# A change to a kernel

A Trainium2 kernel in Tile for eight cores. Each change is traced through the code before it is run; then its result is given, and at the end why.

## The inputs

From the reference program:

~~~python
kernel_name = 'mk_seq_postln_d1_jaxref_r8_6734e9'
~~~

The reference program's inputs, by name, type and shape, before any split over the cores:

~~~text
L0_attn_x: bfloat16 [8, 256, 128]
L0_attn_Wq: bfloat16 [128, 128]
L0_attn_bq: bfloat16 [128]
L0_attn_Wk: bfloat16 [128, 8]
L0_attn_bk: bfloat16 [8]
L0_attn_Wv: bfloat16 [128, 8]
L0_attn_bv: bfloat16 [8]
L0_attn_Wo: bfloat16 [128, 128]
L0_attn_bo: bfloat16 [128]
L0_ffn_g1: bfloat16 [128]
L0_ffn_g2: bfloat16 [128]
L0_ffn_wq: bfloat16 [128, 1024]
L0_ffn_wk: bfloat16 [128, 256]
L0_ffn_wv: bfloat16 [128, 256]
L0_ffn_wo: bfloat16 [1024, 128]
L0_ffn_router_w: bfloat16 [128, 8]
L0_ffn_router_b: bfloat16 [8]
L0_ffn_w1: bfloat16 [8, 128, 256]
L0_ffn_w2: bfloat16 [8, 128, 256]
L0_ffn_w3: bfloat16 [8, 256, 128]
~~~

## The kernel

This version passes the check below. Parts that the changes do not touch are left out, as marked.

~~~python
import numpy as np
import concourse.bass as bass
import concourse.tile as tile
from concourse import mybir
F32 = mybir.dt.float32
F32R = mybir.dt.float32r
BF = mybir.dt.bfloat16
U32 = mybir.dt.uint32
ALU = mybir.AluOpType
ACTF = mybir.ActivationFunctionType
AX = mybir.AxisListType
def input_shard_spec():
    return {"L0_attn_x": (("core_a", "core_b", "hbm"), None, None)}
def _tables():
    t = np.arange(256, dtype=np.float32)
    fr = (1.0 / 10000.0 ** (np.arange(0, 8, 2, dtype=np.float32) / np.float32(8))).astype(np.float32)
    ang = (t[:, None] * fr[None, :]).astype(np.float32)
    s1, c1 = np.sin(ang), np.cos(ang)
    C1 = np.concatenate([c1, -c1], 1).reshape(2, 128, 8).transpose(1, 0, 2).reshape(128, 16)
    S1 = np.concatenate([s1, s1], 1).reshape(2, 128, 8).transpose(1, 0, 2).reshape(128, 16)
    th = (10000.0 ** (-np.arange(0, 64, 2, dtype=np.float32) / 64)).astype(np.float32)
    tk = np.outer(t, th).astype(np.float32)
    c2, s2 = np.cos(tk).T, np.sin(tk).T
    C2 = np.concatenate([c2, c2, c2, c2], 0)
    S2 = np.concatenate([-s2, s2, -s2, s2], 0)
    iota = np.tile(np.arange(8, dtype=np.float32)[None], (128, 1))
    return np.ascontiguousarray(np.concatenate([C1, S1, iota], 1).astype(np.float32)), np.ascontiguousarray(
        np.concatenate([C2, S2], 1).astype(np.float32)
    )
def kernel(tc, ins, outs):
    nc = tc.nc
    out = outs[0]
    A = {k[8:]: v for k, v in ins.items() if k.startswith("L0_attn_")}
    Fi = {k[7:]: v for k, v in ins.items() if k.startswith("L0_ffn_")}
    smallc, ropec = _tables()
    smallc_d = nc.inline_tensor(smallc, name="smallc")
    ropec_d = nc.inline_tensor(ropec, name="ropec")
    rmask_d = nc.inline_tensor(np.tril(np.ones((8, 8), np.float32), -1), name="rmask")
    from contextlib import ExitStack
    PE, ACT, DVE, POOL = mybir.EngineType.PE, mybir.EngineType.Activation, mybir.EngineType.DVE, mybir.EngineType.Pool
    NV = 96
    with ExitStack() as es:
        cp = es.enter_context(tc.sbuf_pool(name="const", bufs=1))
        wk_ = es.enter_context(tc.sbuf_pool(name="work", bufs=1))
        ppool = es.enter_context(tc.sbuf_pool(name="pp", bufs=4))
        psS = es.enter_context(tc.psum_pool(name="psS", bufs=2))
        psm = es.enter_context(tc.psum_pool(name="psm", bufs=1))
        def bank(i, shape, dt=F32, name="sm"):
            return psm.tile(shape, dt, tag="b%d" % i, name="%s_b%d" % (name, i))
        es.enter_context(tc.manual_schedule(engines={PE, ACT, DVE, POOL}))
        warmt = cp.tile([128, 512], BF, name="warmt")
        nc.vector.memset(warmt[:], 0.0)
        wps = bank(3, [128, 512], name="warm")
        def warm(n, cols=512):
            for _ in range(n):
                nc.tensor.matmul(wps[:, 0:cols], lhsT=warmt[:, 0:128], rhs=warmt[:, 0:cols], start=True, stop=True)
        x_sb = cp.tile([128, 2, 128], BF, name="x_sb")
        nc.sync.dma_start(out=x_sb[:], in_=A["x"].rearrange("o (q p) c -> p (o q) c", p=128))
        wall = cp.tile([128, 144], BF, name="wall")
        ball = cp.tile([1, 144], BF, name="ball")
        nc.scalar.dma_start(out=wall[:, 0:128], in_=A["Wq"][:, :])
        nc.sync.dma_start(out=wall[:, 128:136], in_=A["Wk"][:, :])
        nc.scalar.dma_start(out=wall[:, 136:144], in_=A["Wv"][:, :])
        nc.gpsimd.dma_start(out=ball[:, 0:128], in_=A["bq"][:].unsqueeze(0))
        nc.gpsimd.dma_start(out=ball[:, 128:136], in_=A["bk"][:].unsqueeze(0))
        nc.gpsimd.dma_start(out=ball[:, 136:144], in_=A["bv"][:].unsqueeze(0))
        sc_sb = cp.tile([128, 40], F32, name="sc_sb")
        nc.sync.dma_start(out=sc_sb[:], in_=smallc_d[:, :])
        C1 = sc_sb[:, 0:16].rearrange("p (q d) -> p q d", q=2)
        S1 = sc_sb[:, 16:32].rearrange("p (q d) -> p q d", q=2)
        iota = sc_sb[:, 32:40]
        wo1 = cp.tile([128, 128], BF, name="wo1")
        nc.sync.dma_start(out=wo1[:], in_=A["Wo"][:, :])
        bob = cp.tile([128, 128], BF, name="bob")
        nc.sync.dma_start(out=bob[:], in_=A["bo"][:].partition_broadcast(128))
        g1 = cp.tile([128, 1], BF, name="g1")
        nc.sync.dma_start(out=g1[:], in_=Fi["g1"][:].unsqueeze(1))
        wk2 = cp.tile([128, 256], BF, name="wk2")
        nc.sync.dma_start(out=wk2[:], in_=Fi["wk"][:, :])
        wq2 = cp.tile([128, 1024], BF, name="wq2")
        nc.sync.dma_start(out=wq2[:], in_=Fi["wq"][:, :])
        tab2 = cp.tile([128, 2, 256], F32, name="tab2")
        nc.sync.dma_start(out=tab2[:], in_=ropec_d[:, :].rearrange("p (a t) -> p a t", a=2))
        wv2 = cp.tile([128, 256], BF, name="wv2")
        nc.sync.dma_start(out=wv2[:], in_=Fi["wv"][:, :])
        wo2 = cp.tile([128, 8, 128], BF, name="wo2")
        nc.sync.dma_start(out=wo2[:], in_=Fi["wo"].rearrange("(k p) d -> p k d", p=128))
        g2 = cp.tile([128, 1], BF, name="g2")
        nc.sync.dma_start(out=g2[:], in_=Fi["g2"][:].unsqueeze(1))
        g2b = cp.tile([128, 128], BF, name="g2b")
        nc.sync.dma_start(out=g2b[:], in_=Fi["g2"][:].partition_broadcast(128))
        rw_b = cp.tile([128, 8], BF, name="rw_b")
        nc.sync.dma_start(out=rw_b[:], in_=Fi["router_w"][:, :])
        rbb = cp.tile([128, 8], BF, name="rbb")
        nc.sync.dma_start(out=rbb[:], in_=Fi["router_b"][:].partition_broadcast(128))
        pid = nc.sync.partition_id()
        rmask = cp.tile([1, 8], F32, name="rmask_sb")
        nc.sync.dma_start(out=rmask[:], in_=rmask_d[bass.ds(pid, 1), :])
        w1 = cp.tile([128, 8, 256], BF, name="w1")
        nc.sync.dma_start(out=w1[:], in_=Fi["w1"].rearrange("e d h -> d e h"))
        w2 = cp.tile([128, 8, 256], BF, name="w2")
        nc.sync.dma_start(out=w2[:], in_=Fi["w2"].rearrange("e d h -> d e h"))
        w3 = cp.tile([128, 8, 2, 128], BF, name="w3")
        nc.sync.dma_start(out=w3[:], in_=Fi["w3"].rearrange("e (c p) d -> p e c d", p=128))
        idf = cp.tile([128, 128], F32, name="idf")
        idb = cp.tile([128, 128], BF, name="idb")
        onesb = cp.tile([128, 128], BF, name="onesb")
        nc.vector.memset(onesb[:], 1.0)
# ... lines 109 to 114 stand in the diff
        nc.gpsimd.affine_select(out=ustr[:], in_=onesb[:], pattern=[[1, 128]], compare_op=ALU.is_gt, fill=0.0, base=0, channel_multiplier=-1)
        vst = wk_.tile([128, 2, NV], F32R, name="vst")
        vf = wk_.tile([128, 2, 8], F32, name="vf")
        nc.vector.memset(vst[:, :, 18:NV].bitcast(F32), 0.0)
        nc.vector.memset(vst[:, :, 16:18].bitcast(F32), 1.0)
        warm(6)
        xT = wk_.tile([128, 2, 128], BF, name="xT")
        pt = bank(0, [128, 2, 128], BF)
        for q in range(2):
            nc.tensor.transpose(pt[:, q, :], x_sb[:, q, :], idb[:])
        nc.vector.tensor_copy(xT[:], pt[:])
        R = wk_.tile([128, 2, 17, 8], F32, name="R")
        Rb = wk_.tile([128, 2, 17, 8], F32, name="Rb")
        pq = bank(1, [128, 2, 144])
        for q in range(2):
            nc.tensor.matmul(pq[:, q, :], lhsT=xT[:, q, :], rhs=wall[:], start=True, stop=False)
            nc.tensor.matmul(pq[:, q, :], lhsT=onesb[0:1, :], rhs=ball[:], start=False, stop=True)
        warm(4)
        qk = pq[:, :, 0:136].rearrange("p q (h d) -> p q h d", d=8)
        nc.scalar.copy(vf[:], pq[:, :, 136:144])
        nc.vector.tensor_tensor(out=R[:], in0=qk, in1=C1.unsqueeze(2).to_broadcast([128, 2, 17, 8]), op=ALU.mult)
        for a in range(2):
            nc.vector.tensor_tensor(out=Rb[:, :, :, 4 * a : 4 * a + 4], in0=qk[:, :, :, 4 - 4 * a : 8 - 4 * a], in1=S1[:, :, 0:4].unsqueeze(2).to_broadcast([128, 2, 17, 4]), op=ALU.mult)
        nc.vector.tensor_add(R[:], R[:], Rb[:])
        Q32 = wk_.tile([128, 2, 16, 4, 8], BF, name="Q32")
        K32 = wk_.tile([128, 2, 4, 4, 8], BF, name="K32")
        rq = [R[:, q, 0:16, :].unsqueeze(2).to_broadcast([128, 16, 2, 8]) for q in range(2)]
        rk = R[:, :, 16, :].unsqueeze(2).to_broadcast([128, 2, 8, 8])
        kv = K32[:].rearrange("p q c (b a) d -> p q (c b) a d", a=2)
        for q in range(2):
            nc.scalar.copy(Q32[:, q, :, 0:2, :], rq[q])
        nc.vector.tensor_copy(kv[:, :, :, 0, :], rk)
        nc.vector.tensor_tensor(out=kv[:, :, :, 1, :], in0=rk, in1=kv[:, :, :, 0, :], op=ALU.subtract)
        QT = wk_.tile([128, 4, 2, 128], BF, name="QT")
        KT = wk_.tile([128, 2, 128], BF, name="KT")
        pk = bank(0, [128, 2, 128], BF)
        for q in range(2):
            nc.tensor.transpose(pk[:, q, :], K32[:, q].rearrange("p c a d -> p (c a d)"), idb[:])
        for q in range(2):
            nc.vector.tensor_tensor(out=Q32[:, q, :, 2:4, :], in0=rq[q], in1=Q32[:, q, :, 0:2, :], op=ALU.subtract)
        nc.scalar.copy(KT[:], pk[:])
        nc.vector.tensor_copy(vst[:, :, 0:8], vf[:])
        nc.vector.tensor_tensor(out=vst[:, :, 8:16], in0=vf[:], in1=vst[:, :, 0:8].bitcast(F32), op=ALU.subtract)
        pqt = bank(1, [128, 4, 2, 128], BF)
        for j in range(4):
            for q in range(2):
                nc.tensor.transpose(pqt[:, j, q, :], Q32[:, q, 4 * j : 4 * j + 4].rearrange("p h a d -> p (h a d)"), idb[:])
        nc.vector.tensor_copy(QT[:, 0:1], pqt[:, 0:1])
        nc.scalar.copy(QT[:, 1:2], pqt[:, 1:2])
        nc.vector.tensor_copy(QT[:, 2:3], pqt[:, 2:3])
        nc.vector.tensor_copy(QT[:, 3:4], pqt[:, 3:4])
        warm(2)
        wq2s = cp.tile([128, 1024], BF, name="wq2s")
        wk2s = cp.tile([128, 256], BF, name="wk2s")
        g1f = cp.tile([128, 1], F32, name="g1f")
        g2f = cp.tile([128, 1], F32, name="g2f")
        xb = wk_.tile([128, 2, 128], F32, name="xb")
        onesf = cp.tile([1, 128], F32, name="onesf")
        mhalf = cp.tile([128, 2, 1], F32, name="mhalf")
        v2h = wk_.tile([128, 2, 4, 66], F32R, name="v2h")
        nc.vector.memset(v2h[:, :, :, 64:66].bitcast(F32), 1.0)
        nc.vector.memset(mhalf[:], -0.5)
        nc.vector.memset(onesf[:], 1.0)
        def swap_copy(eng, dst, src, h, d):
            dv = dst.rearrange("p (h a d) -> p h a d", a=2, d=d)
# ... lines 180 to 362 stand in the diff
        hTh = wk_.tile([128, 2, 128], BF, name="hTh")
        hTl = wk_.tile([128, 2, 128], BF, name="hTl")
        nc.scalar.mul(hTh[:], phs[:], g2f[:])
        st2 = wk_.tile([128, 2, 6], F32, name="st2")
        mv2 = wk_.tile([128, 2, 2], F32, name="mv2")
        for q in range(2):
            nc.vector.bn_stats(st2[:, q, :], h2[:, q, :])
        for q in range(2):
            nc.vector.bn_aggr(mv2[:, q, :], st2[:, q, :])
        ms2 = wk_.tile([128, 2, 1], F32, name="ms2")
        nc.vector.tensor_tensor(out=ms2[:], in0=mv2[:, :, 0:1], in1=mv2[:, :, 0:1], op=ALU.mult)
        nc.vector.scalar_tensor_tensor(out=ms2[:], in0=ms2[:], scalar=1e-6, in1=mv2[:, :, 1:2], op0=ALU.add, op1=ALU.add)
        rsqrt(ms2[:], ms2[:])
        nc.vector.scalar_tensor_tensor(out=hTl[:], in0=phs[:], scalar=g2f[:], in1=hTh[:], op0=ALU.mult, op1=ALU.subtract)
        pl = bank(2, [128, 2, 8], name="pl")
        for q in range(2):
            nc.tensor.matmul(pl[:, q, :], lhsT=hTh[:, q, :], rhs=rw_b[:], start=True, stop=False)
            nc.tensor.matmul(pl[:, q, :], lhsT=hTl[:, q, :], rhs=rw_b[:], start=False, stop=True)
        lg = wk_.tile([128, 2, 8], F32, name="lg")
        for q in range(2):
            nc.vector.scalar_tensor_tensor(out=lg[:, q, :], in0=pl[:, q, :], scalar=ms2[:, q, :], in1=rbb[:], op0=ALU.mult, op1=ALU.add)
        xf = wk_.tile([128, 2, 128], F32, name="xf")
        xfc = wk_.tile([128, 2, 128], BF, name="xfc")
        for q in range(2):
            nc.scalar.mul(xfc[:, q], h2[:, q], ms2[:, q, :])
        top = wk_.tile([128, 2, 8], F32, name="top")
        idx = wk_.tile([128, 2, 8], U32, name="idx")
        for q in range(2):
            nc.vector.max(top[:, q, :], lg[:, q, :])
        for q in range(2):
            nc.vector.max_index(idx[:, q, :], top[:, q, :], lg[:, q, :])
        idxf = wk_.tile([128, 2, 2], F32, name="idxf")
        nc.vector.tensor_copy(idxf[:], idx[:, :, 0:2])
        oh = wk_.tile([128, 2, 2, 8], BF, name="oh")
        iob = iota.unsqueeze(1).unsqueeze(1).to_broadcast([128, 2, 2, 8])
        nc.vector.tensor_tensor(out=oh[:], in0=idxf[:].unsqueeze(3).to_broadcast([128, 2, 2, 8]), in1=iob, op=ALU.is_equal)
        pxf = bank(3, [128, 2, 128], BF, name="pxf")
        for q in range(2):
            nc.tensor.transpose(pxf[:, q, :], xfc[:, q, :], idb[:])
        xfb = wk_.tile([128, 256], BF, name="xfb")
        nc.scalar.mul(xfb[:], pxf[:].rearrange("p q t -> p (q t)"), g2f[:])
        pc = bank(2, [128, 3, 16], name="pc")
        ohf = [oh[:, q].rearrange("p k e -> p (k e)") for q in range(2)]
        nc.tensor.matmul(pc[:, 2, :], lhsT=onesb[:], rhs=ohf[0], start=True, stop=False)
        nc.tensor.matmul(pc[:, 2, :], lhsT=onesb[:], rhs=ohf[1], start=False, stop=True)
        cnt = wk_.tile([1, 16], F32, name="cnt")
        nc.vector.tensor_copy(cnt[:], pc[0:1, 2, :])
        pc2 = bank(0, [128, 2, 16], name="pc2")
        nc.tensor.matmul(pc2[:, 0, :], lhsT=utri[:], rhs=ohf[0], start=True, stop=False)
        nc.tensor.matmul(pc2[:, 0, :], lhsT=ustr[:], rhs=ohf[1], start=False, stop=True)
        nc.tensor.matmul(pc2[:, 1, :], lhsT=utri[:], rhs=ohf[0], start=True, stop=False)
        nc.tensor.matmul(pc2[:, 1, :], lhsT=utri[:], rhs=ohf[1], start=False, stop=True)
        every = wk_.tile([1, 8, 16], F32, name="every")
        with tc.collective(replica_groups=[list(range(8))], shared_outs=[every[:]], sems=1) as cc:
            cc.remote_dma_broadcast_einops(every[:], cnt[:], remote_sem=cc.sems[0], repeat="R p f -> S p R f")
            cc.wait_inc(cc.sems[0], 16, acquire=[every[:]])
        hb = wk_.tile([128, 8, 2, 256], BF, name="hb")
        ysb = wk_.tile([128, 8, 2, 128], BF, name="ysb")
        ubs = {}
        def uw(e):
            pu = psS.tile([128, 2, 512], F32, tag="S", name="U")
            for c in range(2):
                for n, w in enumerate((w1, w2)):
                    nc.tensor.matmul(pu[:, n, 256 * c : 256 * c + 256], lhsT=w[:, e, 128 * c : 128 * c + 128], rhs=xfb[:], start=True, stop=True)
            ub = ppool.tile([128, 512], F32, name="ub", tag="ub")
            nc.scalar.copy(ub[:], pu[:, 0, :])
            nc.vector.tensor_tensor(out=ub[:], in0=ub[:], in1=pu[:, 1, :], op=ALU.mult)
            ubs[e] = ub
        def gel(e):
            nc.scalar.activation(hb[:, e], ubs.pop(e)[:].rearrange("p (c t) -> p c t", c=2), ACTF.Gelu)
        def ym(e):
            yp = bank(1 + 2 * (e % 2), [128, 2, 128], name="yp")
            for q in range(2):
                for c in range(2):
                    nc.tensor.matmul(yp[:, q, :], lhsT=hb[:, e, c, 128 * q : 128 * q + 128], rhs=w3[:, e, c, :], start=(c == 0), stop=(c == 1))
            (nc.vector.tensor_copy if e % 2 else nc.scalar.copy)(ysb[:, e], yp[:])
        loc = wk_.tile([128, 2, 2, 8], F32, name="loc")
        d01 = wk_.tile([128, 2, 1], F32, name="d01")
        sc = wk_.tile([128, 2, 2], F32, name="sc")
        e01 = wk_.tile([128, 2, 1], F32, name="e01")
        acc = wk_.tile([128, 2, 128], F32, name="acc")
        nc.vector.tensor_tensor(out=d01[:], in0=top[:, :, 1:2], in1=top[:, :, 0:1], op=ALU.subtract)
        nc.scalar.activation(e01[:], d01[:], ACTF.Exp)
        uw(0)
        nc.vector.tensor_copy(loc[:], pc2[:].rearrange("p q (k e) -> p q k e", k=2))
        nc.vector.tensor_tensor(out=loc[:, :, 1, :], in0=loc[:, :, 0, :], in1=loc[:, :, 1, :], op=ALU.add)
        nc.vector.tensor_scalar(out=d01[:], in0=e01[:], scalar1=1.0, scalar2=None, op0=ALU.add)
        nc.vector.reciprocal(sc[:, :, 0:1], d01[:])
        nc.vector.tensor_tensor(out=sc[:, :, 1:2], in0=sc[:, :, 0:1], in1=e01[:], op=ALU.mult)
        gel(0)
        uw(1)
        for q in range(2):
            nc.gpsimd.tensor_tensor(out=acc[:, q], in0=x1p[:, q], in1=h2[:, q], op=ALU.add)
# ... lines 456 to 462 left out
        nc.vector.tensor_tensor(out=evm[:], in0=every[:], in1=rmask[:].unsqueeze(2).to_broadcast([1, 8, 16]), op=ALU.mult)
        pre = wk_.tile([1, 2, 8], F32, name="pre")
        nc.vector.reduce_sum(pre[:].rearrange("p k e -> p (k e)"), evm[:].rearrange("p r f -> p f r"), axis=AX.X)
        nc.vector.tensor_tensor(out=pre[:, 1, :], in0=pre[:, 0, :], in1=pre[:, 1, :], op=ALU.add)
        pp = bank(2, [128, 16], name="ppre")
# ... lines 468 to 472 left out
        nc.vector.tensor_tensor(out=pos[:], in0=loc[:].rearrange("p q k e -> p q (k e)"), in1=pp[:].unsqueeze(1).to_broadcast([128, 2, 16]), op=ALU.add)
        em = wk_.tile([128, 2, 2, 8], F32, name="em")
        nc.vector.scalar_tensor_tensor(out=em[:].rearrange("p q k e -> p (q k e)"), in0=pos[:].rearrange("p q f -> p (q f)"), scalar=256.0, in1=oh[:].rearrange("p q k e -> p (q k e)"), op0=ALU.is_lt, op1=ALU.mult)
        emi = wk_.tile([128, 2, 2, 8], F32, name="emi")
        nc.vector.tensor_tensor(out=emi[:], in0=em[:], in1=iob, op=ALU.mult)
        tm = wk_.tile([128, 2, 2], F32, name="tm")
        asg = wk_.tile([128, 2, 2], F32, name="asg")
        nc.vector.reduce_sum(tm[:], em[:], axis=AX.X)
        nc.vector.reduce_sum(asg[:], emi[:], axis=AX.X)
        nc.vector.tensor_tensor(out=tm[:], in0=tm[:], in1=sc[:], op=ALU.mult)
# ... lines 483 to 485 left out
        nc.vector.tensor_tensor(out=wy[:], in0=tm[:, :, 0:1], in1=tm[:, :, 1:2], op=ALU.add)
# ... lines 487 to 490 left out
        for q in range(2):
            nc.vector.tensor_scalar(out=coef[:, q, :], in0=iota, scalar1=mm[:, q, :], scalar2=wy[:, q, :], op0=ALU.is_equal, op1=ALU.mult)
        wx = wk_.tile([128, 2, 1], F32, name="wx")
        nc.vector.tensor_tensor(out=wx[:], in0=sc[:, :, 0:1], in1=sc[:, :, 1:2], op=ALU.add)
        nc.vector.tensor_tensor(out=wx[:], in0=wx[:], in1=wy[:], op=ALU.subtract)
        dg = wk_.tile([128, 2, 8, 128], BF, name="dg")
        idb8 = idb[:].unsqueeze(1).to_broadcast([128, 8, 128])
        nc.gpsimd.tensor_tensor(out=dg[:, 1], in0=idb8, in1=coef[:, 1, :].unsqueeze(2).to_broadcast([128, 8, 128]), op=ALU.mult)
# ... lines 499 to 501 left out
        for q in range(2):
            nc.vector.scalar_tensor_tensor(out=xf[:, q], in0=h2[:, q], scalar=ms2[:, q, :], in1=g2b[:], op0=ALU.mult, op1=ALU.mult)
            nc.vector.scalar_tensor_tensor(out=acc[:, q], in0=xf[:, q], scalar=wx[:, q, :], in1=acc[:, q], op0=ALU.mult, op1=ALU.add)
# ... lines 505 to 507 left out
        nc.vector.tensor_tensor(out=dg[:, 0], in0=idb8, in1=coef[:, 0, :].unsqueeze(2).to_broadcast([128, 8, 128]), op=ALU.mult)
        gel(7)
        ym(6)
        yc = [bank(0, [128, 128], name="yc0"), bank(2, [128, 128], name="yc1")]
# ... lines 512 to 522 left out
        for q in range(2):
            nc.vector.tensor_tensor(out=acc[:, q], in0=acc[:, q], in1=yc[q][:], op=ALU.add)
        for q in range(2):
            nc.vector.bn_stats(st3[:, q, :], acc[:, q, :])
        for q in range(2):
            nc.vector.bn_aggr(mv3[:, q, :], st3[:, q, :])
        nc.vector.tensor_scalar(out=rs3[:], in0=mv3[:, :, 1:2], scalar1=1e-5, scalar2=None, op0=ALU.add)
        rsqrt(rs3[:], rs3[:])
        for q in range(2):
            nc.vector.tensor_scalar(out=fin[:, q], in0=acc[:, q], scalar1=mv3[:, q, 0:1], scalar2=rs3[:, q, :], op0=ALU.subtract, op1=ALU.mult)
        full = wk_.tile([128, 8, 256], BF, name="full")
        finv = fin[:].rearrange("p q d -> p (q d)")
        with tc.collective(replica_groups=[list(range(8))], shared_outs=[full[:]], sems=1) as cc:
            cc.remote_dma_broadcast_einops(full[:], finv, remote_sem=cc.sems[0], repeat="R p f -> S p R f")
            cc.wait_inc(cc.sems[0], 16, acquire=[full[:]])
        nc.sync.dma_start(out=out.rearrange("r (p two) d -> p r (two d)", two=2), in_=full[:])
~~~

## The check

Each version is built for the chip and then run in the instruction-level simulator with its race detector on. The run must end, and the outputs must be finite and agree with the reference within bounds. A version can fail by a data race, a semaphore race, a deadlock, NaN or inf, wrong values, a read of memory that it has not written, or a refusal by the build. The simulator fills memory that was never written with NaN and refuses most reads of bytes that still belong to an earlier tile. Tile gives a tile its slot at its first write; tiles of one tag take their slots in the order in which the code first writes them, while other ready work may be reordered; a deadlock over slots is found when the kernel is built.

## Change 1, to the kernel above

~~~diff
--- before.py
+++ after.py
@@ -109,6 +109,8 @@
         nc.vector.memset(idf[:], 0.0)
         nc.gpsimd.affine_select(out=idb[:], in_=idf[:], pattern=[[-1, 128]], compare_op=ALU.not_equal, fill=1.0, base=0, channel_multiplier=1)
         nc.gpsimd.affine_select(out=idf[:], in_=idf[:], pattern=[[-1, 128]], compare_op=ALU.not_equal, fill=1.0, base=0, channel_multiplier=1)
+        onescol = cp.tile([128, 1], F32, name="onescol")
+        nc.vector.memset(onescol[:], 1.0)
         utri = cp.tile([128, 128], BF, name="utri")
         ustr = cp.tile([128, 128], BF, name="ustr")
         nc.gpsimd.affine_select(out=utri[:], in_=onesb[:], pattern=[[1, 128]], compare_op=ALU.is_ge, fill=0.0, base=0, channel_multiplier=-1)
@@ -180,183 +182,232 @@
             sv = src.rearrange("p (h a d) -> p h a d", a=2, d=d)
             eng.tensor_copy(dv[:, :, 0, :], sv[:, :, 1, :])
             eng.tensor_copy(dv[:, :, 1, :], sv[:, :, 0, :])
-        o1 = wk_.tile([128, 2, 16, 8], F32, name="o1")
-        o1w = wk_.tile([128, 2, 16, 16], F32, name="o1w")
-        po = [bank(2, [128, 512]), bank(0, [128, 512])]
-        def score_chunk(ps, lhs, rhs):
-            for kb, lo, hi in ((0, 0, 256), (1, 256, 384)):
-                for i in range(2):
-                    nc.tensor.matmul(ps[:, i, lo:hi], lhsT=lhs(i, kb), rhs=rhs(i, kb), start=True, stop=True)
-        def exp_mask(ps, scale):
-            P = ppool.tile([128, 2, 384], F32R, name="P", tag="P")
-            nc.scalar.activation(P[:], ps[:, :, 0:384], ACTF.Exp, scale=scale)
-            for b in (0, 256):
-                pv = P[:, :, b : b + 128]
-                nc.gpsimd.affine_select(out=pv, in_=pv.bitcast(F32), pattern=[[0, 2], [1, 128]], compare_op=ALU.is_ge, fill=0.0, base=0, channel_multiplier=-1)
-            return P
-        Ps = {}
-        for s in range(8 + 2):
-            if s >= 2:
-                P = Ps.pop(s - 2)
-                for i in range(2):
-                    h = 2 * (s - 2) + i
-                    o_ = slice(18 * h, 18 * h + NV)
-                    nc.tensor.matmul(po[0][:, o_], lhsT=P[:, i, 0:128], rhs=vst[:, 0, :], start=True, stop=True)
-                    nc.tensor.matmul(po[1][:, o_], lhsT=P[:, i, 128:256], rhs=vst[:, 0, :], start=True, stop=False)
-                    nc.tensor.matmul(po[1][:, o_], lhsT=P[:, i, 256:384], rhs=vst[:, 1, :], start=False, stop=True)
-            if s < 8:
-                ps = psS.tile([128, 2, 512], F32, tag="S", name="S")
-                def lhs(i, kb, s=s):
-                    r = 32 * ((2 * s + i) % 4)
-                    return KT[r : r + 32, kb, :]
-                def rhs(i, kb, s=s):
-                    h = 2 * s + i
-                    r = 32 * (h % 4)
-                    return QT[r : r + 32, h // 4, kb:2, :].rearrange("p q t -> p (q t)")
-                score_chunk(ps, lhs, rhs)
-                Ps[s] = exp_mask(ps, float(1.0 / np.sqrt(8.0)))
-            if s == 2:
-                nc.vector.tensor_copy(g1f[:], g1[:])
-                nc.vector.tensor_copy(g2f[:], g2[:])
-                nc.vector.tensor_tensor(out=xb[:], in0=x_sb[:], in1=bob[:].unsqueeze(1).to_broadcast([128, 2, 128]), op=ALU.add)
-                swap_copy(nc.vector, wk2s[:], wk2[:], 4, 32)
-                swap_copy(nc.vector, wq2s[:], wq2[:], 16, 32)
-        warm(4)
-        rec1 = wk_.tile([128, 2, 16, 1], F32, name="rec1")
-        for q in range(2):
-            pv = po[q][:, 0:288].rearrange("p (h d) -> p h d", d=18)
-            nc.vector.reciprocal(rec1[:, q], pv[:, :, 16:17])
-            nc.vector.tensor_tensor(out=o1w[:, q], in0=pv[:, :, 0:16], in1=rec1[:, q].to_broadcast([128, 16, 16]), op=ALU.mult)
-            nc.vector.tensor_tensor(out=o1[:, q], in0=o1w[:, q, :, 0:8], in1=o1w[:, q, :, 8:16], op=ALU.add)
-        o1h = wk_.tile([128, 2, 128], BF, name="o1h")
-        o1l = wk_.tile([128, 2, 128], BF, name="o1l")
-        h1 = wk_.tile([128, 2, 128], F32, name="h1")
-        pots = [bank(1, [128, 128]), bank(2, [128, 128])]
-        pas = bank(0, [128, 2, 128])
-        for q in range(2):
-            nc.tensor.transpose(pots[q][:], o1[:, q].rearrange("p h d -> p (h d)"), idf[:])
-            nc.scalar.copy(o1h[:, q], pots[q][:])
-            nc.vector.tensor_tensor(out=o1l[:, q], in0=pots[q][:], in1=o1h[:, q], op=ALU.subtract)
-        for q in range(2):
-            nc.tensor.matmul(pas[:, q, :], lhsT=o1h[:, q, :], rhs=wo1[:], start=True, stop=False)
-            nc.tensor.matmul(pas[:, q, :], lhsT=o1l[:, q, :], rhs=wo1[:], start=False, stop=True)
-        warm(6)
         def rsqrt(dst, src):
             nc.gpsimd.tensor_tensor(out=dst, in0=src, in1=mhalf[:], op=ALU.pow)
-        st1 = wk_.tile([128, 2, 6], F32, name="st1")
-        mv1 = wk_.tile([128, 2, 2], F32, name="mv1")
-        nc.vector.tensor_tensor(out=h1[:], in0=pas[:], in1=xb[:], op=ALU.add)
-        for q in range(2):
-            nc.vector.bn_stats(st1[:, q, :], h1[:, q, :])
-        for q in range(2):
-            nc.vector.bn_aggr(mv1[:, q, :], st1[:, q, :])
-        rs1 = wk_.tile([128, 2, 1], F32, name="rs1")
-        ms1 = wk_.tile([128, 2, 1], F32, name="ms1")
-        nc.vector.tensor_scalar(out=ms1[:], in0=mv1[:, :, 1:2], scalar1=1.0 + 1e-6, scalar2=1e-11, op0=ALU.mult, op1=ALU.add)
-        nc.vector.tensor_scalar(out=rs1[:], in0=mv1[:, :, 1:2], scalar1=1e-5, scalar2=None, op0=ALU.add)
-        rsqrt(ms1[:], ms1[:])
-        rsqrt(rs1[:], rs1[:])
-        x1 = wk_.tile([128, 2, 128], F32, name="x1")
-        x1p = wk_.tile([128, 2, 128], F32, name="x1p")
-        xn = wk_.tile([128, 2, 128], F32, name="xn")
-        xnh = wk_.tile([128, 2, 128], BF, name="xnh")
-        xnl = wk_.tile([128, 2, 128], BF, name="xnl")
-        for q in range(2):
-            nc.vector.tensor_scalar(out=xn[:, q], in0=h1[:, q], scalar1=mv1[:, q, 0:1], scalar2=ms1[:, q, :], op0=ALU.subtract, op1=ALU.mult)
-        pxs = [bank(1, [128, 128]), bank(2, [128, 128])]
-        for q in range(2):
-            nc.tensor.transpose(pxs[q][:], xn[:, q, :], idf[:])
-            nc.scalar.mul(xnh[:, q], pxs[q][:], g1f[:])
-            nc.vector.scalar_tensor_tensor(out=xnl[:, q], in0=pxs[q][:], scalar=g1f[:], in1=xnh[:, q], op0=ALU.mult, op1=ALU.subtract)
-        warm(2)
-        xh = xnh[:].rearrange("p q t -> p (q t)")
-        xl = xnl[:].rearrange("p q t -> p (q t)")
-        v2l = wk_.tile([128, 2, 4, 64], BF, name="v2l")
-        v2f = wk_.tile([128, 2, 4, 64], F32, name="v2f")
-        pab = [None]
-        def proj(wp, wsw):
-            pr = bank(0, [128, 2, 256])
-            for a, w in enumerate((wp, wsw)):
-                nc.tensor.matmul(pr[:, a, :], lhsT=w, rhs=xh, start=True, stop=False)
-                nc.tensor.matmul(pr[:, a, :], lhsT=w, rhs=xl, start=False, stop=True)
-            return pr
-        def rope2(pr, dst):
-            ab = ppool.tile([128, 2, 256], F32, name="ab", tag="ab")
-            nc.vector.tensor_tensor(out=ab[:], in0=pr[:], in1=tab2[:], op=ALU.mult)
-            nc.vector.tensor_tensor(out=dst, in0=ab[:, 0, :], in1=ab[:, 1, :], op=ALU.add)
-        def wcols(w, c):
-            return w[:, 128 * c : 128 * c + 128]
-        k2T = wk_.tile([128, 2, 256], F32, name="k2T")
-        q2T = wk_.tile([128, 8, 256], F32, name="q2T")
-        o2 = wk_.tile([128, 2, 16, 64], F32, name="o2")
-        rec2 = wk_.tile([128, 2, 16, 1], F32, name="rec2")
-        oTh = wk_.tile([128, 8, 256], BF, name="oTh")
-        oTl = wk_.tile([128, 8, 256], BF, name="oTl")
-        rope2(proj(wcols(wk2, 0), wcols(wk2s, 0)), k2T[:, 0, :])
-        pv = bank(2, [128, 2, 256])
-        for q in range(2):
-            nc.tensor.matmul(pv[:, q, :], lhsT=xnh[:, q, :], rhs=wv2[:], start=True, stop=False)
-            nc.tensor.matmul(pv[:, q, :], lhsT=xnl[:, q, :], rhs=wv2[:], start=False, stop=True)
-        pvv = pv[:].rearrange("p q (h d) -> p q h d", h=4)
-        nc.scalar.copy(v2h[:, :, :, 0:64], pvv)
-        rope2(proj(wcols(wq2, 0), wcols(wq2s, 0)), q2T[:, 0, :])
-        rope2(proj(wcols(wk2, 1), wcols(wk2s, 1)), k2T[:, 1, :])
-        nc.vector.tensor_tensor(out=v2l[:], in0=pvv, in1=v2h[:, :, :, 0:64].bitcast(F32), op=ALU.subtract)
-        for q in range(2):
-            nc.vector.tensor_scalar(out=x1[:, q], in0=h1[:, q], scalar1=mv1[:, q, 0:1], scalar2=rs1[:, q, :], op0=ALU.subtract, op1=ALU.mult)
-        for q in range(2):
-            for b in range(2):
-                nc.sync.dma_start(out=x1p[64 * q : 64 * q + 64, b, :], in_=x1[b::2, q, :])
-        pacc = bank(3, [128, 2, 128], name="pacc")
-        po2s = {}
-        for s in range(1, 8 + 4):
-            if s < 8:
-                rope2(proj(wcols(wq2, s), wcols(wq2s, s)), q2T[:, s, :])
-            c = s - 1
-            if 0 <= c < 8:
+        tiles = {}
+        def T(shape, dt, name):
+            if name not in tiles:
+                tiles[name] = wk_.tile(shape, dt, name=name)
+            return tiles[name]
+        def attention(safe):
+            o1 = T([128, 2, 16, 8], F32, name="o1")
+            o1w = T([128, 2, 16, 16], F32, name="o1w")
+            po = [bank(2, [128, 512]), bank(0, [128, 512])]
+            def score_chunk(ps, lhs, rhs):
+                for kb, lo, hi in ((0, 0, 256), (1, 256, 384)):
+                    for i in range(2):
+                        nc.tensor.matmul(ps[:, i, lo:hi], lhsT=lhs(i, kb), rhs=rhs(i, kb), start=True, stop=True)
+            def exp_mask(ps, scale):
+                P = ppool.tile([128, 2, 384], F32R, name="P", tag="P")
+                nc.scalar.activation(P[:], ps[:, :, 0:384], ACTF.Exp, scale=scale)
+                for b in (0, 256):
+                    pv = P[:, :, b : b + 128]
+                    nc.gpsimd.affine_select(out=pv, in_=pv.bitcast(F32), pattern=[[0, 2], [1, 128]], compare_op=ALU.is_ge, fill=0.0, base=0, channel_multiplier=-1)
+                return P
+            def exp_true_max(lhs, rhs, scale):
                 ps = psS.tile([128, 2, 512], F32, tag="S", name="S")
-                def lhs(i, kb, c=c):
-                    return k2T[64 * i : 64 * i + 64, c % 2, 128 * kb : 128 * kb + 128]
-                def rhs(i, kb, c=c):
-                    return q2T[64 * i : 64 * i + 64, c, 128 * kb : 256]
+                for qb, kb, lo in ((0, 0, 0), (1, 0, 128), (1, 1, 256)):
+                    for i in range(2):
+                        nc.tensor.matmul(ps[:, i, lo : lo + 128], lhsT=rhs(i, 0)[:, 128 * qb : 128 * qb + 128], rhs=lhs(i, kb), start=True, stop=True)
+                X = T([128, 2, 384], F32, name="Xs")
+                nc.scalar.copy(X[:], ps[:, :, 0:384])
+                for b in (0, 256):
+                    xv = X[:, :, b : b + 128]
+                    nc.gpsimd.affine_select(out=xv, in_=xv, pattern=[[0, 2], [-1, 128]], compare_op=ALU.is_ge, fill=-3e38, base=0, channel_multiplier=1)
+                nm = T([128, 2, 2], F32, name="nm")
+                rng = (slice(0, 128), slice(128, 384))
+                for qb in range(2):
+                    nc.vector.reduce_max(nm[:, :, qb : qb + 1], X[:, :, rng[qb]], axis=AX.X)
+                nc.vector.tensor_scalar(out=nm[:], in0=nm[:], scalar1=-scale, scalar2=None, op0=ALU.mult)
+                for i in range(2):
+                    for qb in range(2):
+                        nc.scalar.activation(X[:, i, rng[qb]], X[:, i, rng[qb]], ACTF.Exp, scale=scale, bias=nm[:, i, qb : qb + 1])
+                pt_ = psS.tile([128, 2, 512], F32, tag="S", name="S")
+                for i in range(2):
+                    for b in (0, 128, 256):
+                        nc.tensor.transpose(pt_[:, i, b : b + 128], X[:, i, b : b + 128], idf[:])
+                P = ppool.tile([128, 2, 384], F32R, name="P", tag="P")
+                nc.vector.tensor_copy(P[:], pt_[:, :, 0:384])
+                return P
+            def probs(lhs, rhs, scale):
+                if safe:
+                    return exp_true_max(lhs, rhs, scale)
+                ps = psS.tile([128, 2, 512], F32, tag="S", name="S")
                 score_chunk(ps, lhs, rhs)
-                Ps[c] = exp_mask(ps, 0.125)
-            c = s - 2
-            if 0 <= c < 8:
-                P = Ps.pop(c)
-                Pb = P[:].bitcast(BF).rearrange("p i (t two) -> p i t two", two=2)
-                po2 = bank(1, [128, 2, 2, 66])
-                for i in range(2):
-                    kvh = (2 * c + i) % 4
-                    for q, blks in ((0, ((0, 0),)), (1, ((128, 0), (256, 1)))):
-                        for n, (b, kb) in enumerate(blks):
-                            nc.tensor.matmul(po2[:, q, i, :], lhsT=P[:, i, b : b + 128], rhs=v2h[:, kb, kvh, :], start=(n == 0), stop=False)
-                        for n, (b, kb) in enumerate(blks):
-                            nc.tensor.matmul(po2[:, q, i, 0:64], lhsT=Pb[:, i, b : b + 128, 1], rhs=v2l[:, kb, kvh, :], start=False, stop=(n == len(blks) - 1))
-                rec = rec2[:, :, 2 * c : 2 * c + 2, :]
-                nc.vector.reciprocal(rec, po2[:, :, :, 64:65])
-                nc.vector.tensor_tensor(out=o2[:, :, 2 * c : 2 * c + 2, :], in0=po2[:, :, :, 0:64], in1=rec.to_broadcast([128, 2, 2, 64]), op=ALU.mult)
-            c = s - 3
-            if 0 <= c < 8:
-                pt2 = bank(2, [128, 2, 128])
-                for q in range(2):
-                    nc.tensor.transpose(pt2[:, q, :], o2[:, q, 2 * c : 2 * c + 2, :].rearrange("p h d -> p (h d)"), idf[:])
-                pf = pt2[:].rearrange("p q t -> p (q t)")
-                nc.scalar.copy(oTh[:, c], pf)
-                nc.vector.tensor_tensor(out=oTl[:, c], in0=pf, in1=oTh[:, c], op=ALU.subtract)
-            c = s - 4
-            if 0 <= c < 8:
-                for j in range(2):
-                    for n, src in enumerate((oTh, oTl)):
-                        w = src[:, c].rearrange("p (t two) -> p two t", two=2)[:, j, :]
-                        nc.tensor.matmul(pacc[:, j, :], lhsT=w, rhs=wo2[:, c, :], start=(c == 0 and j == 0 and n == 0), stop=(c == 7 and n == 1), skip_group_check=True)
-        warm2 = bank(1, [128, 512], name="warm2")
-        def warmb(n):
-            for _ in range(n):
-                nc.tensor.matmul(warm2[:], lhsT=warmt[:, 0:128], rhs=warmt[:], start=True, stop=True)
-        warmb(2)
-        h2 = wk_.tile([128, 2, 128], F32, name="h2")
-        nc.vector.tensor_tensor(out=h2[:], in0=pacc[:], in1=x1p[:], op=ALU.add)
+                return exp_mask(ps, scale)
+            Ps = {}
+            for s in range(8 + 2):
+                if s >= 2:
+                    P = Ps.pop(s - 2)
+                    for i in range(2):
+                        h = 2 * (s - 2) + i
+                        o_ = slice(18 * h, 18 * h + NV)
+                        nc.tensor.matmul(po[0][:, o_], lhsT=P[:, i, 0:128], rhs=vst[:, 0, :], start=True, stop=True)
+                        nc.tensor.matmul(po[1][:, o_], lhsT=P[:, i, 128:256], rhs=vst[:, 0, :], start=True, stop=False)
+                        nc.tensor.matmul(po[1][:, o_], lhsT=P[:, i, 256:384], rhs=vst[:, 1, :], start=False, stop=True)
+                if s < 8:
+                    def lhs(i, kb, s=s):
+                        r = 32 * ((2 * s + i) % 4)
+                        return KT[r : r + 32, kb, :]
+                    def rhs(i, kb, s=s):
+                        h = 2 * s + i
+                        r = 32 * (h % 4)
+                        return QT[r : r + 32, h // 4, kb:2, :].rearrange("p q t -> p (q t)")
+                    Ps[s] = probs(lhs, rhs, float(1.0 / np.sqrt(8.0)))
+                if s == 2 and not safe:
+                    nc.vector.tensor_copy(g1f[:], g1[:])
+                    nc.vector.tensor_copy(g2f[:], g2[:])
+                    nc.vector.tensor_tensor(out=xb[:], in0=x_sb[:], in1=bob[:].unsqueeze(1).to_broadcast([128, 2, 128]), op=ALU.add)
+                    swap_copy(nc.vector, wk2s[:], wk2[:], 4, 32)
+                    swap_copy(nc.vector, wq2s[:], wq2[:], 16, 32)
+            warm(4)
+            rec1 = T([128, 2, 16, 1], F32, name="rec1")
+            for q in range(2):
+                pv = po[q][:, 0:288].rearrange("p (h d) -> p h d", d=18)
+                nc.vector.reciprocal(rec1[:, q], pv[:, :, 16:17])
+                nc.vector.tensor_tensor(out=o1w[:, q], in0=pv[:, :, 0:16], in1=rec1[:, q].to_broadcast([128, 16, 16]), op=ALU.mult)
+                nc.vector.tensor_tensor(out=o1[:, q], in0=o1w[:, q, :, 0:8], in1=o1w[:, q, :, 8:16], op=ALU.add)
+            o1h = T([128, 2, 128], BF, name="o1h")
+            o1l = T([128, 2, 128], BF, name="o1l")
+            h1 = T([128, 2, 128], F32, name="h1")
+            pots = [bank(1, [128, 128]), bank(2, [128, 128])]
+            pas = bank(0, [128, 2, 128])
+            for q in range(2):
+                nc.tensor.transpose(pots[q][:], o1[:, q].rearrange("p h d -> p (h d)"), idf[:])
+                nc.scalar.copy(o1h[:, q], pots[q][:])
+                nc.vector.tensor_tensor(out=o1l[:, q], in0=pots[q][:], in1=o1h[:, q], op=ALU.subtract)
+            for q in range(2):
+                nc.tensor.matmul(pas[:, q, :], lhsT=o1h[:, q, :], rhs=wo1[:], start=True, stop=False)
+                nc.tensor.matmul(pas[:, q, :], lhsT=o1l[:, q, :], rhs=wo1[:], start=False, stop=True)
+            warm(6)
+            st1 = T([128, 2, 6], F32, name="st1")
+            mv1 = T([128, 2, 2], F32, name="mv1")
+            nc.vector.tensor_tensor(out=h1[:], in0=pas[:], in1=xb[:], op=ALU.add)
+            for q in range(2):
+                nc.vector.bn_stats(st1[:, q, :], h1[:, q, :])
+            for q in range(2):
+                nc.vector.bn_aggr(mv1[:, q, :], st1[:, q, :])
+            rs1 = T([128, 2, 1], F32, name="rs1")
+            ms1 = T([128, 2, 1], F32, name="ms1")
+            nc.vector.tensor_scalar(out=ms1[:], in0=mv1[:, :, 1:2], scalar1=1.0 + 1e-6, scalar2=1e-11, op0=ALU.mult, op1=ALU.add)
+            nc.vector.tensor_scalar(out=rs1[:], in0=mv1[:, :, 1:2], scalar1=1e-5, scalar2=None, op0=ALU.add)
+            rsqrt(ms1[:], ms1[:])
+            rsqrt(rs1[:], rs1[:])
+            x1 = T([128, 2, 128], F32, name="x1")
+            x1p = T([128, 2, 128], F32, name="x1p")
+            xn = T([128, 2, 128], F32, name="xn")
+            xnh = T([128, 2, 128], BF, name="xnh")
+            xnl = T([128, 2, 128], BF, name="xnl")
+            for q in range(2):
+                nc.vector.tensor_scalar(out=xn[:, q], in0=h1[:, q], scalar1=mv1[:, q, 0:1], scalar2=ms1[:, q, :], op0=ALU.subtract, op1=ALU.mult)
+            pxs = [bank(1, [128, 128]), bank(2, [128, 128])]
+            for q in range(2):
+                nc.tensor.transpose(pxs[q][:], xn[:, q, :], idf[:])
+                nc.scalar.mul(xnh[:, q], pxs[q][:], g1f[:])
+                nc.vector.scalar_tensor_tensor(out=xnl[:, q], in0=pxs[q][:], scalar=g1f[:], in1=xnh[:, q], op0=ALU.mult, op1=ALU.subtract)
+            warm(2)
+            xh = xnh[:].rearrange("p q t -> p (q t)")
+            xl = xnl[:].rearrange("p q t -> p (q t)")
+            v2l = T([128, 2, 4, 64], BF, name="v2l")
+            v2f = T([128, 2, 4, 64], F32, name="v2f")
+            pab = [None]
+            def proj(wp, wsw):
+                pr = bank(0, [128, 2, 256])
+                for a, w in enumerate((wp, wsw)):
+                    nc.tensor.matmul(pr[:, a, :], lhsT=w, rhs=xh, start=True, stop=False)
+                    nc.tensor.matmul(pr[:, a, :], lhsT=w, rhs=xl, start=False, stop=True)
+                return pr
+            def rope2(pr, dst):
+                ab = ppool.tile([128, 2, 256], F32, name="ab", tag="ab")
+                nc.vector.tensor_tensor(out=ab[:], in0=pr[:], in1=tab2[:], op=ALU.mult)
+                nc.vector.tensor_tensor(out=dst, in0=ab[:, 0, :], in1=ab[:, 1, :], op=ALU.add)
+            def wcols(w, c):
+                return w[:, 128 * c : 128 * c + 128]
+            k2T = T([128, 2, 256], F32, name="k2T")
+            q2T = T([128, 8, 256], F32, name="q2T")
+            o2 = T([128, 2, 16, 64], F32, name="o2")
+            rec2 = T([128, 2, 16, 1], F32, name="rec2")
+            oTh = T([128, 8, 256], BF, name="oTh")
+            oTl = T([128, 8, 256], BF, name="oTl")
+            rope2(proj(wcols(wk2, 0), wcols(wk2s, 0)), k2T[:, 0, :])
+            pv = bank(2, [128, 2, 256])
+            for q in range(2):
+                nc.tensor.matmul(pv[:, q, :], lhsT=xnh[:, q, :], rhs=wv2[:], start=True, stop=False)
+                nc.tensor.matmul(pv[:, q, :], lhsT=xnl[:, q, :], rhs=wv2[:], start=False, stop=True)
+            pvv = pv[:].rearrange("p q (h d) -> p q h d", h=4)
+            nc.scalar.copy(v2h[:, :, :, 0:64], pvv)
+            rope2(proj(wcols(wq2, 0), wcols(wq2s, 0)), q2T[:, 0, :])
+            rope2(proj(wcols(wk2, 1), wcols(wk2s, 1)), k2T[:, 1, :])
+            nc.vector.tensor_tensor(out=v2l[:], in0=pvv, in1=v2h[:, :, :, 0:64].bitcast(F32), op=ALU.subtract)
+            for q in range(2):
+                nc.vector.tensor_scalar(out=x1[:, q], in0=h1[:, q], scalar1=mv1[:, q, 0:1], scalar2=rs1[:, q, :], op0=ALU.subtract, op1=ALU.mult)
+            for q in range(2):
+                for b in range(2):
+                    nc.sync.dma_start(out=x1p[64 * q : 64 * q + 64, b, :], in_=x1[b::2, q, :])
+            pacc = bank(3, [128, 2, 128], name="pacc")
+            po2s = {}
+            for s in range(1, 8 + 4):
+                if s < 8:
+                    rope2(proj(wcols(wq2, s), wcols(wq2s, s)), q2T[:, s, :])
+                c = s - 1
+                if 0 <= c < 8:
+                    def lhs(i, kb, c=c):
+                        return k2T[64 * i : 64 * i + 64, c % 2, 128 * kb : 128 * kb + 128]
+                    def rhs(i, kb, c=c):
+                        return q2T[64 * i : 64 * i + 64, c, 128 * kb : 256]
+                    Ps[c] = probs(lhs, rhs, 0.125)
+                c = s - 2
+                if 0 <= c < 8:
+                    P = Ps.pop(c)
+                    Pb = P[:].bitcast(BF).rearrange("p i (t two) -> p i t two", two=2)
+                    po2 = bank(1, [128, 2, 2, 66])
+                    for i in range(2):
+                        kvh = (2 * c + i) % 4
+                        for q, blks in ((0, ((0, 0),)), (1, ((128, 0), (256, 1)))):
+                            for n, (b, kb) in enumerate(blks):
+                                nc.tensor.matmul(po2[:, q, i, :], lhsT=P[:, i, b : b + 128], rhs=v2h[:, kb, kvh, :], start=(n == 0), stop=False)
+                            for n, (b, kb) in enumerate(blks):
+                                nc.tensor.matmul(po2[:, q, i, 0:64], lhsT=Pb[:, i, b : b + 128, 1], rhs=v2l[:, kb, kvh, :], start=False, stop=(n == len(blks) - 1))
+                    rec = rec2[:, :, 2 * c : 2 * c + 2, :]
+                    nc.vector.reciprocal(rec, po2[:, :, :, 64:65])
+                    nc.vector.tensor_tensor(out=o2[:, :, 2 * c : 2 * c + 2, :], in0=po2[:, :, :, 0:64], in1=rec.to_broadcast([128, 2, 2, 64]), op=ALU.mult)
+                c = s - 3
+                if 0 <= c < 8:
+                    pt2 = bank(2, [128, 2, 128])
+                    for q in range(2):
+                        nc.tensor.transpose(pt2[:, q, :], o2[:, q, 2 * c : 2 * c + 2, :].rearrange("p h d -> p (h d)"), idf[:])
+                    pf = pt2[:].rearrange("p q t -> p (q t)")
+                    nc.scalar.copy(oTh[:, c], pf)
+                    nc.vector.tensor_tensor(out=oTl[:, c], in0=pf, in1=oTh[:, c], op=ALU.subtract)
+                c = s - 4
+                if 0 <= c < 8:
+                    for j in range(2):
+                        for n, src in enumerate((oTh, oTl)):
+                            w = src[:, c].rearrange("p (t two) -> p two t", two=2)[:, j, :]
+                            nc.tensor.matmul(pacc[:, j, :], lhsT=w, rhs=wo2[:, c, :], start=(c == 0 and j == 0 and n == 0), stop=(c == 7 and n == 1), skip_group_check=True)
+            warm2 = bank(1, [128, 512], name="warm2")
+            def warmb(n):
+                for _ in range(n):
+                    nc.tensor.matmul(warm2[:], lhsT=warmt[:, 0:128], rhs=warmt[:], start=True, stop=True)
+            warmb(2)
+            h2 = T([128, 2, 128], F32, name="h2")
+            nc.vector.tensor_tensor(out=h2[:], in0=pacc[:], in1=x1p[:], op=ALU.add)
+            return h2, x1p, rec1, rec2
+        h2, x1p, rec1, rec2 = attention(False)
+        sf = wk_.tile([128, 2, 32], F32, name="sf")
+        sfs = wk_.tile([128, 1], F32, name="sfs")
+        for n, r in enumerate((rec1, rec2)):
+            rv = r[:].rearrange("p q h o -> p (q h o)")
+            nc.vector.tensor_scalar(out=sf[:, n], in0=rv, scalar1=1e-30, scalar2=None, op0=ALU.is_gt)
+            nc.vector.scalar_tensor_tensor(out=sf[:, n], in0=rv, scalar=1e25, in1=sf[:, n], op0=ALU.is_lt, op1=ALU.mult)
+        nc.vector.reduce_sum(sfs[:], sf[:].rearrange("p a b -> p (a b)"), axis=AX.X)
+        pfl = bank(2, [1, 1], name="pfl")
+        nc.tensor.matmul(pfl[:], lhsT=sfs[:], rhs=onescol[:], start=True, stop=True)
+        flag = wk_.tile([1, 1], mybir.dt.int32, name="flag")
+        nc.vector.tensor_scalar(out=flag[:], in0=pfl[:], scalar1=8192.0, scalar2=None, op0=ALU.is_lt)
+        fv = nc.values_load(flag[0:1, 0:1], min_val=0, max_val=1)
+        with tc.If(fv == 1):
+            attention(True)
         phs = bank(0, [128, 2, 128], name="phs")
         for q in range(2):
             nc.tensor.transpose(phs[:, q, :], h2[:, q, :], idf[:])
~~~

### Trace

1. The diff, hunk by hunk.
 - Hunk 1: adds `onescol` [128,1] F32 in `const`, set by a DVE memset.
 - Hunk 2a: moves `rsqrt` up; adds the cache `T`, which creates one `work` tile per name.
 - Hunk 2b: wraps both attention stages in `attention(safe)`. Inside are the tags `b0` to `b3`, `S`, `P`, `ab`, and the calls `warm(4)`, `warm(6)`, `warm(2)`.
 - Hunk 2c: adds `exp_true_max`: tiles `Xs` [128,2,384] F32 and `nm` [128,2,2] F32, two `S` tiles and one `P` tile per call.
 - Hunk 2d: calls `attention(False)`, computes a flag through `sf`, `sfs`, `pfl` (tag `b2`) and `flag`, then `values_load` and `tc.If(fv == 1)` around `attention(True)`.

2. `onescol` and `rsqrt`. The memset writes all 128 partitions of `onescol` long before the matmul into `pfl` reads it. `rsqrt` reads `mhalf`, memset above the hunk, and is still defined before the later `rsqrt(ms2[:], ms2[:])`. Both close.

3. Names after the move. Later printed code reads `h2` and `x1p` (`in0=x1p[:, q], in1=h2[:, q]`). `return h2, x1p, rec1, rec2` supplies them from the first call, and the second call writes the same tiles through `T`. `Ps` is now local and is filled and popped inside one call. `ppool` and `psS` are outer names. No missing name turns up in the printed lines.

4. The flag arithmetic. `rec1` and `rec2` each give 2*16 = 32 values per partition, so `rv` is [128,32] and `sf[:, n]` matches. For ordinary softmax sums every entry passes `is_gt 1e-30` and `is_lt 1e25`, so `sfs` is 64 in each partition. The matmul sums 128*64 = 8192 exactly in fp32; `8192 < 8192` is false and `flag` is 0. `pfl` is [1,1] F32 in PSUM and is read by DVE, which is legal; `flag` is int32 in SBUF. On ordinary data the branch is not taken, so values come from the same path as before.

5. Operands of `exp_true_max`. For `qb, kb, lo` = (0,0,0), (1,0,128), (1,1,256), `rhs(i, 0)[:, 128*qb : 128*qb+128]` is [32,128] in stage one and [64,128] in stage two, and `lhs(i, kb)` starts on the same partition. Each `i` writes its own 2 KiB bank of `ps`, so different row tiles do not share a bank in one chunk. GpSimd touches only `X` in SBUF, as the Trainium skill's PSUM page requires, since that engine cannot access PSUM. The mask keeps `p - j >= 0` with query on the partition, which is right. The transpose of F32 `X` by F32 `idf` writes F32 PSUM. Legal as written.

6. Slots of tag `S`, `bufs=2`. In a safe call `ps` takes one slot and is read by `nc.scalar.copy(X[:], ...)`; `pt_` takes the other and is read by `tensor_copy(P[:], ...)`. All accesses to each tile end before the slot comes round again two tiles later. There is no cycle on `S`. `P` has four slots and at most a few live tiles, so that closes too.

7. Space. `Xs` adds 3072 bytes, `nm` 16, `sf` 256, and `sfs`, `flag`, `onescol` a few each. The growth is small. PSUM keeps 2*2 banks for `S` and four for `b0` to `b3`, eight in all, because no new tag appears.

8. Tags `b0`, `b1`, `b2` under two calls. In the first call `po` takes `b2` and `b0`, then `pots`/`pas`, `pxs`, `proj`, `pv`, `po2`, `pt2` and `warm2` follow. Each of these is a fresh `bank(...)` tile whose accesses end before its successor's first write. In the second call each is created anew, after `pfl` on `b2`. After the block, `phs` takes `b0` and `pl` takes `b2`. Every tile is finished before the next one of its tag starts, so these three close.

9. Tag `b3`. Is every tile of it likewise finished before its successor? The first tile is made outside the function: `wps = bank(3, [128, 512], name="warm")`, written by each `warm(n)` through `nc.tensor.matmul(wps[:, 0:cols], ...)`. The pool has `bufs=1`, so tag `b3` has one slot. The next tile is `pacc = bank(3, [128, 2, 128], name="pacc")` inside `attention`.

10. The order on `b3`, run by hand.
 - Before the function: `warm(6)`, `warm(4)`, `warm(2)` write `wps`, which holds slot 0.
 - `attention(False)`: `warm(4)`, `warm(6)`, `warm(2)` write `wps` again. Then `pacc` #1 is first written when `c = s - 4 = 0`, at `s = 4`, by the matmul with `start=(c == 0 and j == 0 and n == 0)`. That first write needs slot 0.
 - `attention(True)`: after its stage-one loop, `warm(4)` writes `wps` once more, then `warm(6)` and `warm(2)`. `wps` is captured by `warm` and is not created anew. Only later does `pacc` #2 ask for slot 0.

11. Does the old code have such a late use? There `warm(2)` after `pxs` is the last printed call to `warm`; after that warming uses `warmb` on the new tile `warm2` in `b1`. So `wps` was dead when `pacc` came, and the slot passed on. In the changed code the last access to `wps` is the `warm(2)` inside the `tc.If` body.

12. Consequence. A tile's release depends on all its accessors, and those now include the matmuls inside the If. `pacc` #1 therefore waits for PE instructions that stand after it. PE is in `tc.manual_schedule(engines={PE, ACT, DVE, POOL})`, so PE work keeps code order and the later `warm` matmuls cannot come first. The If needs `flag`, which needs `rec2`, which the first call's stage two computes, and the If is scheduled as a unit. `pacc` #1 waits for the release of `wps`; the release waits for `warm` in the second call; that call stands behind `pacc` #1. The cycle is closed.

13. Does the untaken branch remove it? No. The slot is assigned while building, where the traced instructions of the branch count whatever `flag` turns out to be. Does another `b3` slot exist? No, `psm` is opened with `bufs=1`.

14. Remaining places. The `x1p` DMAs on the sync queue in the branch rewrite tiles of the first call, with dependencies tracked by the framework. The handling of `values_load` and `fv == 1` by the builder is not shown and carries no weight here.

15. Forecast. The arithmetic, shapes, space and other tags hold. The one certain fault, met on every schedule and before any simulation, is the single `b3` slot: `wps` is still used in the second call after `pacc` of the first call must have taken its slot. The build should report a deadlock over slots.

Verdict before the run: it deadlocks (chance of passing: 4 in 100).

### Result

The version deadlocked.

~~~text
concourse.bass_interp.DeadlockException: Deadlock detected!
Tile pacc_b3_489 (needed by I-613, InstMatmult from kernel.py::387) is waiting for a slot of tag 'b3' of pool 'psm' (bufs=1); all of that tag's slots are held by warm_b3_113.
If the tiles on a line above must be live at the same time, raise bufs= for their tag or give some of them another tag.
Core 0, ins I-614, InstMatmult from kernel.py::387 deadlocked waiting for instruction I-613, InstMatmult from kernel.py::387 to start in instruction I-614
Core 0, ins I-615, InstMatmult from kernel.py::387 deadlocked waiting for instruction I-614, InstMatmult from kernel.py::387 to start in instruction I-615
Core 0, ins I-618, InstMatmult from kernel.py::317 deadlocked waiting for instruction I-616, InstMatmult from kernel.py::387 to start in instruction I-618
Core 0, ins I-619, InstMatmult from kernel.py::318 deadlocked waiting for instruction I-618, InstMatmult from kernel.py::317 to start in instruction I-619
Core 0, ins I-620, InstMatmult from kernel.py::317 deadlocked waiting for instruction I-619, InstMatmult from kernel.py::318 to start in instruction I-620
Core 0, ins I-621, InstMatmult from kernel.py::318 deadlocked waiting for instruction I-620, InstMatmult from kernel.py::317 to start in instruction I-621
Core 0, ins I-621, InstMatmult from kernel.py::318 deadlocked waiting for instruction I-619, InstMatmult from kernel.py::318 to start in instruction I-621
Core 0, ins I-623, InstTensorTensor from kernel.py::322 deadlocked waiting for instruction I-619, InstMatmult from kernels/tile_
~~~

## Trying a fix

Steps 9 to 12 found it: `pacc_b3_489`, needed by I-613, waits for the single `b3` slot held by `warm_b3_113`, the tile `wps`. The repair can end each warm tile's accesses before the next `pacc`; allocating it inside `warm` covers every call and keeps the warming.

~~~diff
--- before.py
+++ after.py
@@ -51,6 +51,6 @@
         warmt = cp.tile([128, 512], BF, name="warmt")
         nc.vector.memset(warmt[:], 0.0)
-        wps = bank(3, [128, 512], name="warm")
         def warm(n, cols=512):
+            wps = bank(3, [128, 512], name="warm")
             for _ in range(n):
                 nc.tensor.matmul(wps[:, 0:cols], lhsT=warmt[:, 0:128], rhs=warmt[:, 0:cols], start=True, stop=True)
~~~

Each `warm` call now has its own `b3` tile, finished when its matmuls end. The first `pacc` follows the last of the first call, the branch's warm tiles follow the `h2` read of that `pacc`, and `pxf` follows the second. `bufs=1` suffices and no space is added. The remaining risk is a fault hidden behind the deadlock, in `values_load`, the If unit or the tile reuse across it, which no run has yet exercised. Chance of passing: 70 in 100.

The patched version passed the check.

The pass confirms the cause: with a fresh tile per `warm` call the `b3` order closes, and the check finds nothing else. The patch cures the fault and keeps the change and its warming whole. In the branch the first `warm(4)` now has to follow the `h2` read of `pacc`, an order already set by the flag. The arithmetic of `attention(True)` is likely not proven by this pass, and the patched version was not run on a chip.

## Why change 1 failed

The rule, one slot held until every accessor of its tile is done, comes from the framework and the message. An access traced inside a `tc.If` body counts as well, whether or not the branch is taken. Before the change the last printed `warm(2)` stood ahead of the only `pacc`, so a tile made once and captured by `warm` was already finished when the slot was asked for.

On a chip. The build stops while the instructions are being ordered, so no program exists and nothing reaches a chip.

The trace in hindsight. The forecast was right. Steps 9 to 12 decided it, and they hold. Step 8 holds too: its list covers `b0` to `b2`, as its heading says, and each tile in it is a fresh `bank(...)` tile. The pass of the patched version shows `values_load`, `fv == 1` and the new operands accepted by the check; with the flag at 0 on ordinary data, the values of `exp_true_max` are likely not run.

To carry over. When straight code becomes a function called twice, check each tile it captures from outside: a use in the second call keeps that tile's slot past the first call's next tile of the same tag, and with one slot the order cannot close unless that use may still be placed ahead of that next tile.
